# A change to a kernel

A Trainium2 kernel in raw Bass. Each change is traced through the code before it is run; then its result is given, and at the end why.

## The inputs

From the reference program:

~~~python
kernel_name = 'mk_xattn_ffn_d1_seqx_r2_6bf6b0'
~~~

The reference program's inputs, by name, type and shape:

~~~text
x: float32 [32, 512, 512]
ctx_1024: float32 [32, 512, 512]
L0_ffn_W_exp: float32 [512, 2048]
L0_ffn_b_exp: float32 [2048]
L0_ffn_up_weights: float32 [11, 1024, 2, 2]
L0_ffn_up_bias: float32 [2048]
L0_ffn_down_weights: float32 [11, 1024, 2, 2]
L0_ffn_W_con: float32 [2048, 512]
L0_ffn_b_con: float32 [512]
L0_ffn_down_bias: float32 [512]
~~~

## The kernel

This version passes the check below. Parts that the changes do not touch are left out, as marked.

~~~python
import concourse.bass as bass
from concourse import mybir
from contextlib import ExitStack
def xattn_ffn_program(nc, x_in, ctx_in, w_exp, b_exp, up_w, up_bias, down_w, w_con, b_con, down_bias, out):
    f32 = mybir.dt.float32
    f32r = mybir.dt.float32r
    i32 = mybir.dt.int32
    ALU = mybir.AluOpType
    ACT = mybir.ActivationFunctionType
    P = 128
    B, S, D = x_in.shape
    H = w_exp.shape[1]
    KD = D // P
    KH = H // P
# ... lines 15 to 21 left out
    J = 4
# ... lines 23 to 28 left out
    NM = 7
    RING = 8
    PER = NP * NM
    NX = 16
    MOVES = G * G
    XPOS = (0, 1, 4, 2, 5, 3, 6)
    XORDER = (0, 1, 3, 5, 2, 4, 6)
    W2_APART = 0
    W2_W1F = {1: 2, 2: 10, 3: 4, 4: 12, 6: 6, 7: 14}
    W2_DIRECT = {8: (0, 1), 9: (1, 0), 10: (1, 1), 11: (0, 0)}
    W2_NEXT_X = {13: 0, 14: 1, 5: 2, 12: 3}
# ... lines 40 to 46 stand in the diff
    NPRE = len(W1_ORDER)
    def token_rows(a):
        return a.rearrange("b s d -> (b s) d").rearrange("(g t j i) d -> g t i j d", g=G, t=T, j=J, i=Q)
    x_rows, ctx_rows, out_rows = token_rows(x_in), token_rows(ctx_in), token_rows(out)
    w1_dram = nc.dram_tensor("w1_products", (PER, P, 4 * P), f32, kind="Internal").ap()
    late_dram = nc.dram_tensor("w1_folded", (2, P, (NP - NPRE) * D), f32, kind="Internal").ap()
    up_dram = nc.dram_tensor("up_low_folded", (KH, P, D), f32, kind="Internal").ap()
    w2_dram = nc.dram_tensor("w2_split", (NP, P, 2, 2, D), f32, kind="Internal").ap()
    es = ExitStack()
    with es:
        def sb(name, shape, dt=f32, stack=es):
            return stack.enter_context(nc.sbuf_tensor(name, shape, dt))
        def sem(name):
            return es.enter_context(nc.semaphore(name))
        fold = ExitStack()
        wexp = sb("wexp", [P, KD, H], stack=fold)
        WT = sb("WT", [P, KH, D], stack=fold)
        wcon = sb("wcon", [P, KH, D], stack=fold)
        Z = sb("Z", [P, KH, D], stack=fold)
        HX = sb("HX", [P, 2, R, P], stack=fold)
        LX = sb("LX", [P, 2, KH, P], stack=fold)
        half = sb("half", [P, KH * P // 2], stack=fold)
        sel = sb("sel", [P, HIGH + 2, 2, P], stack=fold)
        fold.close()
        over = ExitStack()
        W1f = sb("W1f", [P, KH, KD, P], stack=over)
        w1_first = sb("w1_first", [P, 3, 2, 2 * P], f32r, stack=over)
        sb("gap_wt", [P, 20 * P], stack=over)
        csrc_a = sb("csrc_a", [P, 32 * P], f32r, stack=over)
        csrc_b = sb("csrc_b", [P, 32 * P], f32r, stack=over)
        sb("gap_wcon", [P, 80 * P], stack=over)
        parts_up = sb("parts_up", [P, 8 * P], f32r, stack=over)
        sb("gap_hx", [P, 60 * P], stack=over)
        sel_parts = sb("sel_parts", [P, 2, 2, P], f32r, stack=over)
        top_sel = sb("top_sel", [P, 4, 2, P], f32r, stack=over)
        stmp = sb("stmp", [P, 2, 4, 2 * P], stack=over)
        over.close()
        sums = ExitStack()
        sb("gap_next_x", [P, 304 * P], stack=sums)
        w2x = sb("w2x", [P, 4, 2, D], f32r, stack=sums)
        sums.close()
        folded = ExitStack()
        low_folded = sb("low_folded", [P, KH, D], stack=folded)
        folded.close()
        early = ExitStack()
        w2s = sb("w2s", [P, KH, D], f32r, stack=early)
        early.close()
        ghi = sb("ghi", [P, 2, 4, J * P], f32r)
        glo = sb("glo", [P, 2, 4, J * P], f32r)
        raw = sb("raw", [P, 2, KD, J * P])
        w1r = sb("w1r", [P, RING, 2, 2 * P], f32r)
        w2r = sb("w2r", [P, 2, 2, 2, D], f32r)
        g32 = sb("g32", [P, 4, J * P])
        st = sb("st", [P, 3, J * P])
# ... lines 101 to 109 stand in the diff
        kvT = sb("kvT", [P, D // Q, Q])
        decay = sb("decay", [P, D])
        bias_row = sb("bias_row", [P, D])
        ident = sb("ident", [P, P])
        scr = sb("scr", [P, 8 * P])
        carry = sb("carry", [P, D // Q])
# ... lines 116 to 159 left out
        ps = [es.enter_context(nc.psum_tensor(f"ps{i}", [P, 512], f32)) for i in range(8)]
        ps_a, ps_b, ps_c, ps_yb = ps[0:4]
        ps_ya = ps[4:8]
        end_bank = (ps_yb, ps_a, ps_c, ps_b)
        ps_f = ps[5:8]
# ... lines 165 to 186 left out
        coef_spread = sem("coef_spread")
# ... lines 188 to 190 left out
        yb_step = sem("yb_step")
        gelu_even_ready = sem("gelu_even_ready")
        bias_columns_ready = sem("bias_columns_ready")
        rank_matrix_ready = sem("rank_matrix_ready")
        gelu_ranked = sem("gelu_ranked")
        gelu_bias_ready = sem("gelu_bias_ready")
# ... lines 197 to 204 stand in the diff
        wsum_ready = sem("wsum_ready")
        top_spread = sem("top_spread")
        top_zeroed = sem("top_zeroed")
        top_sel_ready = sem("top_sel_ready")
        sel_padded = sem("sel_padded")
        lanes_ready = sem("lanes_ready")
# ... lines 211 to 270 left out
        FOLD = [("WT", k, "dve" if k in (1, 3) else "act") for k in range(KH)]
        FOLD += [("low_up", k, "act") for k in range(KH)]
        FOLD += [("high_up", r, "act") for r in range(12)]
        FOLD += [("bcol", 0, "act")]
        FOLD += [("high_up", r, "act") for r in range(12, R)]
        FOLD += [("turn_high", q, "act") for q in range(R // 4)]
        FOLD += [("high_dn", r, "act") for r in range(4)]
        FOLD += [("bias_low", 0, "act")]
        FOLD += [("high_dn", r, "act") for r in range(4, 8)]
        FOLD += [("bias_turn", 0, "act")]
        FOLD += [("high_dn", r, "act") for r in range(8, R - 3)]
        FOLD += [("tokens", i, "act") for i in range(2)]
# ... lines 283 to 296 stand in the diff
            who, count = kept_count[fold_at(kind, i)]
# ... lines 298 to 303 stand in the diff
        LOW_PLACE = [(0, 448), (0, 384), (0, 256), (0, 0), (1, 0), (2, 0)]
        HIGH_PLACE = [(4, 448), (4, 384), (4, 256), (4, 0)]
        LOWS = LOW - 1
        WHOLE = range(2)
        PARTED = range(LOWS - 2, LOWS)
        PARTS = len(PARTED) + 1
# ... lines 310 to 324 left out
        UP_DONE = LOWS + HIGH
        ALL_DONE = 2 * UP_DONE
# ... lines 327 to 341 left out
        def kept(kind, i, bank):
            whole = bank[:, :]
# ... lines 344 to 351 left out
            if kind == "bias_low":
                return bias_by_block, bank[0:KH, 0:P]
# ... lines 354 to 363 left out
            if kind == "tokens":
                return raw[:, i // J, :, :].rearrange("p c (g j i) -> p c g j i", g=G, j=J)[:, :, :, i % J, :],\
                    whole.rearrange("p (c g i) -> p c g i", c=KD, g=G)
            assert kind == "back"
            return wcon[:, i, :], whole
        def w2_slot(i):
            slot = W2_USE[i][0]
            if slot in W2_W1F:
                return w2s[:, W2_W1F[slot]:W2_W1F[slot] + 2, :]
            if slot in W2_DIRECT:
                par, kk = W2_DIRECT[slot]
                return w2r[:, par, kk, :, :]
            if slot == W2_APART:
                return w2s[:, 1:NP + 2:NP, :]
            return w2x[:, W2_NEXT_X[slot], :, :]
# ... lines 379 to 413 left out
        def late_source(m):
            if m < 2:
                return late_top[:, 2 * m * P:2 * (m + 1) * P]
            return late_low[:, 2 * P:4 * P] if m == NM - 1 else late_sum[:, m - 2, :]
        def late_number(p, m):
            return (p - NPRE) * NM + m + 1
        def late_in_slot(slot, before=PER):
            return len([n for n in range(NPRE * NM, before) if n % RING == slot])
# ... lines 422 to 462 left out
        def _(sp):
# ... lines 464 to 476 left out
            for k in range(KH):
                who, count = kept_count[fold_at("low_up", k)]
                sp.wait_ge(fold_kept[who], count)
# ... lines 480 to 488 left out
            sp.wait_ge(coef_spread, spread_count(1, LOWS - 1))
# ... lines 490 to 501 left out
            def store_w1(n):
                p = W1_ORDER[n]
                for g, (m0, m1) in enumerate(GROUPS):
                    sp.wait_ge(w1_lo, NG * n + g + 1)
                    sp.dma_start(w1_dram[p * NM + m0:p * NM + m1].rearrange("m p n -> p m n"),
                                 w1_stage(n, g).rearrange("p m a n -> p m (a n)").bitcast(f32))\
                      .then_inc(w1_store_of(n, g)[0], NX)
            def store_w2(i):
                k = W2_ORDER[i]
                who, count = kept_count[fold_at("low_dn", i)]
                sp.wait_ge(fold_kept[who], count)
                to, src = w2_dram[k % NP, :, k // NP], w2_slot(i)
                if W2_USE[i][0] != W2_APART:
                    to, src = to.rearrange("p a d -> p (a d)"), src.rearrange("p a d -> p (a d)")
                sp.dma_start(to, src.bitcast(f32)).then_inc(w2_stored[W2_USE[i][0]], NX)
# ... lines 517 to 524 left out
            sp.wait_ge(w1_stored[0][0], NX)
            load_w1(RING - 1, RING - 1)
            store_w1(3)
            for i in range(5):
                store_w2(i)
            def load_late(p):
# ... lines 531 to 538 stand in the diff
                sp.dma_start(late_top[:, :], late_dram[0][:, cols]).then_inc(late_loaded, NX)
                sp.dma_start(late_low[:, :], late_dram[1][:, cols]).then_inc(late_loaded, NX)
            def store_late(p, ms):
                for m in ms:
                    n = p * NM + m
                    sp.wait_ge(late_lo_ready, late_number(p, m))
                    sp.dma_start(w1_dram[n], w1r[:, n % RING, :, :].rearrange("p a n -> p (a n)").bitcast(f32))\
                      .then_inc(late_kept[n % RING], NX)
            def refill(u, p, m, last):
                n = p * NM + m + RING
                if last and n >= PER:
                    return
                if u == 0 and NPRE * NM <= n < PER:
# ... lines 552 to 554 left out
                sp.wait_ge(m_done, u * PER + (p * NM + m + 1))
# ... lines 556 to 569 left out
            def body(u, par, first, last):
# ... lines 571 to 574 left out
                for p in range(NP):
# ... lines 576 to 578 left out
                    for m in range(NM):
# ... lines 580 to 583 left out
                        if first and p >= NPRE and m == 2:
                            store_late(p, range(4, NM))
# ... lines 586 to 590 left out
                        if first and p == 0 and m in (2, 3, 4):
                            store_w2(3 + m)
                        if first and p == 0 and m == 4:
                            sp.wait_ge(fold_made, fold_at("tokens", 2 * J - 1) + 1)
                            load_tokens(kv, 0, ctx_rows, u * 2 + 2, ctx_loaded[0])
                        if first and p == 0 and m == NM - 1:
# ... lines 597 to 604 stand in the diff
                            sp.wait_ge(xlo_ready, (u + 1) * NM)
                            load_tokens(raw[:, 1, :, :], 0, ctx_rows, u * 2 + 3, ctx_loaded[1])
                        if p == 1 and m == 2 and not first:
                            store(u - 1, 1 - par)
                        if go and p == 1 and m == 5:
                            if first:
# ... lines 611 to 613 left out
                        if go and p == 4 and m < G:
                            if m == 0:
                                sp.wait_ge(xlo_ready, (u + 1) * NM)
# ... lines 617 to 632 left out
        def _(pool):
            nc.gpsimd.memset(ident[:, :], 0.0).then_inc(ident_zero, 1)
            pool.wait_ge(ident_zero, 1)
            nc.gpsimd.affine_select(out=ident[:, :], in_=ident[:, :], compare_op=ALU.not_equal, fill=1.0, base=0,
# ... lines 637 to 674 left out
            pool.wait_ge(fold_made, fold_at("low_up", KH - 1) + 1)
            nc.gpsimd.memset(top_parts[1].bitcast(f32), 0.0).then_inc(top_zeroed, 1)
            def high_matrix(dn):
                pool.wait_ge(path_product, ALL_DONE if dn else UP_DONE)
                pool.wait_ge(mask_ready, 1)
                if dn:
                    pool.wait_ge(coef_spread, ALL_DONE)
# ... lines 682 to 770 left out
            pool.wait_ge(m_done, NM - 2)
            pool.wait_ge(bias_row_ready, 1)
            add_bias(1, 1, xs[0])
            pool.wait_ge(m_done, NM)
# ... lines 775 to 787 left out
            def late_lo(p, ms):
                for m in ms:
                    slot = (p * NM + m) % RING
# ... lines 791 to 794 left out
            def body_first(x):
# ... lines 796 to 815 left out
                late_lo(NPRE + 3, range(NM))
# ... lines 817 to 828 left out
                pool.dma_start(out_rows[g, end * 2], xs[end % 2][Q * g:Q * g + Q, 0:J, :]).then_inc(last_stored, NX)
        @block.scalar
        def _(act):
            load_coefs(act, up_w, 0)
            load_top(act, up_w, 0)
            act.dma_start(bias_rows[0:KH, :], b_exp.rearrange("(k p) -> k p", p=P)).then_inc(bias_loaded, NX)
# ... lines 835 to 849 stand in the diff
            def square(u, h):
                act.wait_ge(ctx_loaded[h], (u + 1) * (G * NX))
                act.activation(ctx_rows_of(h), ctx_rows_of(h), ACT.Square).then_inc(squared, 1)
            def coefs_hi(dn, stage):
                act.wait_ge(low_loaded[dn], LOW_LOADS * NX)
                act.wait_ge(parts_zeroed[dn], 1)
                act.activation(low_part(dn, stage, 0), low_whole(dn, stage), ACT.Copy).then_inc(coef_hi, 1)
            def normalise(j):
                act.wait_ge(shift_step, 3)
                act.wait_ge(x1_ready, J)
                act.activation(kv[:, j, :], xs[0][:, j, :], ACT.Identity, bias=shift[:, 0, j:j + 1],
                               scale=rstd2[:, j:j + 1]).then_inc(xn_ready, 1)
            def weights_hi(n, groups=range(NG)):
# ... lines 863 to 866 left out
                for g in groups:
                    if g == 2:
                        act.wait_ge(wsum_ready, 4 * n + 4)
                    stored, count = w1_store_of(n, g)
                    wait(act, stored, count * NX)
                    act.activation(w1_stage(n, g)[:, :, 0, :], w1_group(n, g), ACT.Copy).then_inc(w1_hi, 1)
            def tokens_hi(u, m, first):
                if not first:
# ... lines 875 to 880 stand in the diff
                elif m == 5:
                    if first:
                        wait_kept(act, "tokens", 2 * J - 1)
                    else:
                        act.wait_ge(xT_moved[1], moved_by(u))
                else:
                    act.wait_ge(xsum_ready, u * 4 + {3: 1, 4: 2, 2: 3, 6: 4}[m])
                act.activation(xop[:, XPOS[m], 0, :, :], x_source(m), ACT.Copy).then_inc(xhi_ready, 1)
            def top_hi(dn):
                act.wait_ge(top_loaded[dn], NX)
                act.wait_ge(top_zeroed, dn + 1)
                act.activation(top_part(dn, 0), top_whole(dn), ACT.Copy).then_inc(coef_hi, 1)
            act.wait_ge(ident_ready, 1)
            act.activation(scr[:, 1016:1024], ident[:, 0:8], ACT.Gelu)
# ... lines 895 to 912 left out
            act.wait_ge(mask_ready, 1)
            for e in range(E):
                last = act.activation(HX[:, 0, :, :].rearrange("p r (k e) -> p r k e", e=E)[:, :, :, e],
                                      high_full.rearrange("p (r k) -> p r k", r=R), ACT.Copy, scale=same_e[:, e:e + 1])
            last.then_inc(high_matrix_ready, 1)
            for r in range(R):
# ... lines 919 to 926 stand in the diff
                    normalise((r - 9) // 2)
            for q in range(R // 4):
                fold_step("turn_high", q)
            weights_hi(0)
            for r in range(3):
                fold_step("high_dn", r)
            act.wait_ge(high_matrix_ready, 2)
            act.activation(rank_matrix.rearrange("p (r e) -> p r e", e=E), rank_major(ident[:, :]), ACT.Copy)\
# ... lines 935 to 947 left out
            for i in range(2):
                fold_step("tokens", i)
            for r in range(13, R):
                fold_step("high_dn", r)
            for i in range(2, J):
                fold_step("tokens", i)
            weights_hi(3)
            for q in range(KH // 4):
                fold_step("turn_low", q)
            for k in range(4):
                fold_step("back", k)
            for k in range(4, 10):
# ... lines 960 to 985 stand in the diff
                    act.activation(st[:, i, :], bank[:, :], ACT.Copy).then_inc(copied, 1)
                def gelu_summed(p, q, k):
                    act.wait_ge(h_ready, u * (NP * 3) + (p * 3 + q + 1))
                    act.activation(g32[:, q, :], g32[:, q, :], ACT.Gelu, bias=gelu_bias[:, k:k + 1])\
                       .then_inc(gelu_ready, 1)
                def gelu_direct(p, q, k):
                    act.wait_ge(m_done, u * PER + (p * NM + NM))
# ... lines 993 to 996 left out
                def round_g(p, q, n):
# ... lines 998 to 1000 left out
                    act.activation(ghi[:, p % 2, q, :], g32[:, q, :], ACT.Copy).then_inc(ghi_ready, 1)
                def late_hi(p, ms):
                    for m in ms:
                        n = p * NM + m
# ... lines 1005 to 1008 left out
                        if 2 <= m < NM - 1:
                            act.wait_ge(late_summed, 4 * (p - NPRE) + (2, 2, 3, 4)[m - 2])
                        act.activation(w1r[:, slot, 0, :], late_source(m), ACT.Copy).then_inc(late_hi_ready, 1)
                for p in range(NP):
# ... lines 1013 to 1016 left out
                    if first and p == 0:
                        tokens_hi(u, 4, True)
                    if first and p == 2:
                        square(u + 1, 1)
                    if ahead:
                        tokens_hi(u + 1, 0, False)
                    if behind:
                        tokens_hi(u, 2, False)
                        tokens_hi(u, 4, False)
                    copy(p, 1, ps_b, 2)
                    if behind:
                        tokens_hi(u, 6, False)
                    if first and p == 0:
                        for k in (W2_BEHIND, W2_BEHIND + 1):
                            fold_step("low_dn", k)
                        copy(p, 2, ps_c, 3)
                        act.wait_ge(w1_stored[0][0], NPRE // 2 * NX)
                        act.wait_ge(w1_stored[0][1], NPRE // 2 * NX)
                        tokens_hi(u, 6, True)
                        for slot in (W2_APART, 1, 2):
                            act.wait_ge(w2_stored[slot], NX)
                        act.wait_ge(gelu_ranked, 1)
                        act.activation(gelu_bias[:, :], ps_yb[:, 0:KH], ACT.Copy).then_inc(gelu_bias_ready, 1)
                        act.wait_ge(gelu_bias_ready, 1)
                    if first and p == 1:
                        act.wait_ge(w2_stored[3], 2 * NX)
                        for slot in (4, 6, 7):
                            act.wait_ge(w2_stored[slot], NX)
                    gelu_summed(p, 0, p)
                    round_g(p, 0, 1)
                    if first and p == 0:
                        for k in range(W2_BEHIND + 2, KH):
                            fold_step("low_dn", k)
                    if first and p == 1:
                        square(u + 1, 0)
                    if ahead:
                        tokens_hi(u + 1, 1, False)
                    if not (first and p == 0):
                        copy(p, 2, ps_c, 3)
                    if later:
                        late_hi(p + 1, (0, 1))
# ... lines 1058 to 1065 left out
                    if ahead:
                        tokens_hi(u + 1, 3, False)
# ... lines 1068 to 1079 left out
                    if ahead:
                        tokens_hi(u + 1, 5, False)
# ... lines 1082 to 1085 left out
        def _(dve):
# ... lines 1087 to 1097 left out
            nc.vector.reduce_sum(same_e, ident[:, :].rearrange("p (k e) -> p e k", e=E), axis=mybir.AxisListType.X)\
# ... lines 1099 to 1106 left out
            def path_products(dn, first, stages, places, full, spare, outer):
                prev = None
                for stage in range(stages):
                    n = outer << (stage + 1)
                    cur = (full if (stages - 1 - stage) % 2 == 0 else spare)[:, 0:n]
                    bank, col = places[stage]
                    dve.wait_ge(coef_spread, spread_count(dn, first + max(stage, PARTED[0] - 1)))
                    if prev is None:
                        last = nc.vector.tensor_copy(cur.rearrange("p (o a l) -> p o a l", o=outer, a=2),
                                                     spread_view(ps[bank][:, col:col + n], first, stage, outer))
                    else:
# ... lines 1118 to 1120 left out
                        for c in range(banks):
                            coef = spread_view(ps[bank + c][:, col:col + m], first, stage, outer // banks)
# ... lines 1123 to 1149 left out
            def top_products(dn):
                dve.wait_ge(path_product, spreads(dn, LOWS - 1))
                for c, bank in enumerate(TOP_PLACE[dn]):
                    dve.wait_ge(top_spread, dn * TOPS + c + 1)
                    whole, paths = LX[:, dn, 4 * c:4 * c + 4, :], half[:, 2 * c * P:2 * (c + 1) * P]
                    coef = spread_view(ps[bank][:, :], 0, LOW - 1, KH // 4)
# ... lines 1156 to 1161 left out
                    else:
                        last = path_stage(nc.vector, flat(whole), paths, coef, LOW - 1)
                last.then_inc(low_matrix_ready, 1)
            def high_products(dn):
                if dn:
                    dve.wait_ge(high_matrix_ready, 1)
# ... lines 1168 to 1177 stand in the diff
                elif FOLD[n][2] == "dve":
                    dve.wait_ge(fold_made, n + 1)
                    nc.vector.tensor_copy(*kept(kind, i, bank)).then_inc(fold_kept["dve"], 1)
            def weights_lo(n):
                for g, (m0, m1) in enumerate(GROUPS):
                    dve.wait_ge(w1_hi, NG * n + g + 1)
# ... lines 1184 to 1242 left out
            def normalise(u, h, x, j):
# ... lines 1244 to 1248 left out
                if u == 0:
# ... lines 1250 to 1253 left out
                    if h:
                        dve.wait_ge(fold_made, fold_at("tokens", j) + 1)
# ... lines 1256 to 1269 left out
            def tokens_lo(u, m):
                dve.wait_ge(xhi_ready, u * NM + (XPOS[m] + 1))
                nc.vector.tensor_tensor(out=xop[:, XPOS[m], 1, :, :], in0=x_source(m),
                                        in1=xop[:, XPOS[m], 0, :, :].bitcast(f32), op=ALU.subtract).then_inc(xlo_ready, 1)
            def token_sum(u, i, first=False):
                r11, r12 = raw[:, 0, 0:2, :], raw[:, 1, 0:2, :]
                r21, r22 = raw[:, 0, 2:4, :], raw[:, 1, 2:4, :]
                if i == 0:
                    if first:
                        wait_kept(dve, "tokens", 2 * J - 1)
                    else:
                        dve.wait_ge(xT_moved[1], moved_by(u))
                    dve.wait_ge(xlo_ready, u * NM + 1)
                if i in (1, 2, 3):
                    dve.wait_ge(xsum_ready, u * 4 + i)
                if i == 2:
                    dve.wait_ge(xlo_ready, u * NM + (XPOS[3] + 1))
                out, a, b = ((r11, r12, r11), (r12, r22, r12), (r11, r22, r11), (r21, r21, r11))[i]
                nc.vector.tensor_tensor(out=out, in0=a, in1=b, op=ALU.subtract).then_inc(xsum_ready, 1)
# ... lines 1289 to 1324 left out
            scan_chunk(1, 1, 3)
            gate(1, 1, xs[0], 0)
            weights_lo(2)
            gate(1, 1, xs[0], 1)
            gate(1, 1, xs[0], 2)
            gate(1, 1, xs[0], 3)
# ... lines 1331 to 1355 stand in the diff
                if u == 0:
                    dve.wait_ge(bias_added, 2 * J)
                nc.vector.tensor_tensor(out=x[:, j, :], in0=ps_ya[j][:, :], in1=x[:, j, :], op=ALU.add)\
                    .then_inc(ya_out, 1)
            def add_b(u, p, x, j):
                dve.wait_ge(d_done, u * (NP * 2 * J) + (p * 2 * J + 2 * j + 2))
# ... lines 1362 to 1367 left out
            def body(u, par, first, last):
# ... lines 1369 to 1374 left out
                def block_sum(p, n, bank, i, m):
                    q = (0, 1, 2)[n]
                    dve.wait_ge(m_done, u * PER + (p * NM + m + 1))
# ... lines 1378 to 1380 left out
                    nc.vector.tensor_tensor(out=by_chunk(g32[:, q, :]), in0=by_token(bank[:, :]),
# ... lines 1382 to 1387 left out
                for p in range(NP):
# ... lines 1389 to 1394 left out
                    if old:
                        tokens_lo(u, 5)
                        tokens_lo(u, 2)
                        token_sum(u, 3)
# ... lines 1399 to 1407 left out
                    if go and p == 5:
                        scan_chunk(tb, 1, 3)
                    if go and p == 6:
                        gate(tb, 1, nxt, 3)
                    block_sum(p, 0, ps_a, 0, 1)
                    take_b(p - 1, 0)
                    if old:
                        tokens_lo(u, 4)
                    if first and p == 0:
                        for k in (W2_BEHIND, W2_BEHIND + 1):
                            fold_step("low_dn", k)
                        tokens_lo(u, 6)
                    if go and p == 1 and not first:
                        scan_chunk(ta, 0, 1)
                    if go and p == 2 and first:
                        scan_chunk(ta, 0, 3)
                    if go and p == 2 and not first:
                        stats1(u + 1, 0, nxt, range(J))
                    if go and p == 3:
# ... lines 1427 to 1431 left out
                    if go and p == 6:
                        normalise(u + 1, 1, nxt, 0)
                        normalise(u + 1, 1, nxt, 1)
                    if go and p == 7:
                        tokens_lo(u + 1, 0)
                    low_part(p, 0)
                    take_b(p - 1, 1)
                    block_sum(p, 1, ps_b, 2, 4)
                    if first and p == 0:
                        for k in range(W2_BEHIND + 2, KH):
                            fold_step("low_dn", k)
                    if old:
                        tokens_lo(u, 6)
                        finish_a(u - 1, nxt, 0)
                        finish_a(u - 1, nxt, 1)
                    if go and p == 1:
                        scan_chunk(ta, 0, 0 if first else 2)
                    if go and p == 2 and first:
                        stats1(u + 1, 0, nxt, range(J))
# ... lines 1451 to 1462 left out
                    if go and p == 7:
                        token_sum(u + 1, 0)
                        tokens_lo(u + 1, 1)
                        token_sum(u + 1, 1)
# ... lines 1467 to 1485 left out
                    if go and p == 7:
                        tokens_lo(u + 1, 3)
                        token_sum(u + 1, 2)
# ... lines 1489 to 1495 left out
            def finish_end(j):
                dve.wait_ge(d_done, end * (NP * 2 * J) + ((NP - 1) * 2 * J + (3 if j < 2 else 4)))
                nc.vector.tensor_tensor(out=x_end[:, j, :], in0=ps_ya[j][:, :], in1=x_end[:, j, :], op=ALU.add)\
# ... lines 1499 to 1512 left out
        def _(pe):
            pe.wait_ge(ident_ready, 1)
            def spread(dn):
                def stage_spread(src, place, stage, choice, order):
                    rows, off, n = src_place(stage)
                    bank, col = place
                    v = src[0:rows, off:off + n].rearrange(order, o=KH, a=2, b=2)
                    for bit in range(2):
                        last = nc.tensor.matmul(ps[bank][:, col:col + n // 2], sel[0:rows, choice, bit, :],
                                                v[:, :, :, :, bit], start=(bit == 0), stop=(bit == 1))
                    last.then_inc(coef_spread, 1)
                def whole_spread(place, stage):
                    bank, col = place
                    n = 2 << stage
                    for i in range(n):
                        at = col + i * KH
                        last = nc.tensor.matmul(ps[bank][:, at:at + KH], low_lanes[dn][:, n - 2 + i, :], ident[0:KH, 0:KH],
                                                start=True, stop=True)
                    last.then_inc(coef_spread, 1)
                def parted_spread(place, stage):
                    rows, off, n = src_place(stage)
                    bank = place[0]
                    for c in range(n // 1024):
                        for bit in range(2):
                            at = off + bit * (n // 2) + c * 512
                            last = nc.tensor.matmul(ps[bank + c][:, :], sel_parts[:, stage - PARTED[0], bit, :],
                                                    low_parts[dn][:, at:at + 512],
                                                    start=(bit == 0), stop=(bit == 1))
                    last.then_inc(coef_spread, 1)
# ... lines 1542 to 1571 left out
                    pe.wait_ge(high_loaded[dn], HIGH_LOADS * NX)
                    pe.wait_ge(sel_ready, 2 * (len(PARTED) + len(PLAIN) + HIGH))
                    if dn:
                        pe.wait_ge(path_product, UP_DONE)
                    for b in stages:
                        stage_spread(high_src[dn], HIGH_PLACE[b], b, b, "q (l o a b) -> q o a l b")
# ... lines 1578 to 1586 stand in the diff
                        .then_inc(fold_made, 1)
                    return
                if kind == "bcol":
                    pe.wait_ge(bias_loaded, 4 * NX)
                    nc.tensor.transpose(bank[:, 0:2 * KH], bias_rows, ident[0:2 * KH, 0:2 * KH]).then_inc(fold_made, 1)
                    return
                if kind == "bias_low":
                    pe.wait_ge(bias_columns_ready, 2)
                    for k in range(KH):
                        last = nc.tensor.matmul(bank[0:KH, 0:P], bias_column[k // 8][:, k % 8, :], LX[:, 0, k, :],
                                                start=(k == 0), stop=(k == KH - 1))
                    last.then_inc(fold_made, 1)
                    return
                if kind == "bias_turn":
                    wait_kept(pe, "bias_low", 0)
                    nc.tensor.transpose(bank[:, 0:KH], bias_by_block, ident[0:KH, 0:KH]).then_inc(fold_made, 1)
                    return
                if kind == "low_dn":
                    k = W2_ORDER[i]
# ... lines 1606 to 1616 stand in the diff
                for c in range(4):
                    o = bank[:, c * P:(c + 1) * P]
                    block_c = slice(c * P, (c + 1) * P)
                    if kind == "WT":
                        last = nc.tensor.transpose(o, wexp[:, c, i * P:(i + 1) * P], ident[:, :])
                    elif kind == "high_up":
                        last = nc.tensor.matmul(o, Z[:, i, block_c], HX[:, 0, i, :], start=True, stop=True)
                    elif kind == "turn_high":
                        last = nc.tensor.transpose(o, HX[:, 1, 4 * i + c, :], ident[:, :])
                    elif kind == "high_dn":
                        last = nc.tensor.matmul(o, wcon[:, i, block_c], HX[:, 1, i, :], start=True, stop=True)
                    elif kind == "turn_low":
                        last = nc.tensor.transpose(o, LX[:, 1, 4 * i + c, :], ident[:, :])
                    elif kind == "tokens":
                        last = nc.tensor.transpose(o, kv[:, i % J, block_c], ident[:, :])
                    elif kind == "back":
                        last = nc.tensor.transpose(o, Zd[:, c, i * P:(i + 1) * P], ident[:, :])
                last.then_inc(fold_made, 1)
# ... lines 1635 to 1668 left out
            for r in range(R):
# ... lines 1670 to 1677 left out
                if r == R - 4:
                    for i in range(2):
                        fold_step("tokens", i)
            for i in range(2, J):
                fold_step("tokens", i)
# ... lines 1683 to 1687 left out
            for k in range(KH):
                if k == 10:
                    for i in range(J, J + 2):
                        fold_step("tokens", i)
                fold_step("back", k)
            for i in range(J + 2, 2 * J):
                fold_step("tokens", i)
            wait_kept(pe, "turn_low", KH // 4 - 1)
            def product(u, p, m, first):
                n = p * NM + m
                slot = n % RING
                if p == 0:
                    pe.wait_ge(xlo_ready, u * NM + (XPOS[m] + 1))
                if first and p >= NPRE:
                    pe.wait_ge(late_lo_ready, late_number(p, m))
                elif first and n < NM:
                    pe.wait_ge(w1_lo, NG * (NPRE - 1) + [m0 <= m < m1 for m0, m1 in GROUPS].index(True) + 1)
                else:
                    skipped = 0 if first else late_in_slot(slot)
                    pe.wait_ge(w1_loaded[slot], (u * (PER // RING) + n // RING + (slot == RING - 1) - skipped) * NX)
                if m == 0 and not (first and p == 0):
                    pe.wait_ge(gelu_ready, u * (NP * 4) + (p * 4 - 1))
                if m == 2:
                    pe.wait_ge(copied, u * (NP * 3) + (p * 3 + 1))
                if m == 3 and not (first and p == 0):
                    pe.wait_ge(h_ready, u * (NP * 3) + p * 3)
                if m == 4:
                    pe.wait_ge(copied, u * (NP * 3) + (p * 3 + 2))
                if m == 5:
                    pe.wait_ge(copied, u * (NP * 3) + (p * 3 + 3))
                if m == 6:
                    pe.wait_ge(h_ready, u * (NP * 3) + (p * 3 + 2))
                bank = (ps_b, ps_a, ps_b, ps_c, ps_b, ps_c, ps_b)[m]
                opens = m in (0, 1, 3)
                terms = [(w, v, c) for c in range(2) for w, v in ((0, 0), (0, 1), (1, 0))]
                for i, (w, v, c) in enumerate(terms):
                    last = nc.tensor.matmul(bank[:, :], w1r[:, slot, w, c * P:(c + 1) * P], xop[:, XPOS[m], v, c, :],
                                            start=(opens and i == 0), stop=(i == len(terms) - 1), skip_group_check=True)
                last.then_inc(m_done, 1)
            terms_of = ((ghi, 0), (ghi, 1), (glo, 0))
            def down_a(u, p, part, first):
                kk, js = part // 2, (0, 1) if part % 2 == 0 else (2, 3)
                q = (0, 3)[kk]
                if first and p == 0 and part == 0:
                    wait_kept(pe, "low_dn", KH - 2)
                    wait_kept(pe, "low_dn", KH - 1)
# ... lines 1734 to 1740 left out
                for j in js:
                    for i, (g, w) in enumerate(terms_of):
                        last = nc.tensor.matmul(ps_ya[j][:, :], g[:, p % 2, q, j * P:(j + 1) * P], w2r[:, p % 2, kk, w, :],
                                                start=(p == 0 and kk == 0 and i == 0),
                                                stop=(p == NP - 1 and kk == 1 and i == 2), skip_group_check=True)
# ... lines 1746 to 1757 left out
            def body(u, par, first, last):
                def before(p, part, j):
                    if p:
                        if part is not None:
                            down_a(u, p - 1, part, first)
                        else:
                            down_b(u, p - 1, j, first)
                    elif not first:
                        if part is not None:
                            down_a(u - 1, NP - 1, part, False)
# ... lines 1768 to 1787 stand in the diff
                for p in range(int(first), NP):
                    product(u, p, 0, first)
                    before(p, 0, None)
                    product(u, p, 1, first)
                    before(p, None, 0)
                    product(u, p, 2, first)
                    before(p, 1, None)
                    product(u, p, 3, first)
                    before(p, None, 1)
                    product(u, p, 4, first)
                    before(p, 2, None)
                    product(u, p, 5, first)
                    before(p, None, 2)
                    product(u, p, 6, first)
# ... lines 1802 to 1839 left out
~~~

## The check

Each version is built for the chip and then run in the instruction-level simulator with its race detector on. The run must end, and the outputs must be finite and agree with the reference within bounds. A version can fail by a data race, a semaphore race, a deadlock, NaN or inf, wrong values, a read of memory that it has not written, or a refusal by the build. The simulator fills memory that was never written with NaN and refuses most reads of bytes that still belong to an earlier tile. The race detector takes semaphore waits and drains, with what follows from them, as order. Queue order serves between TensorE's matmuls and transposes, except in the row-tile case below; on another engine it does not order a compute instruction's write after an earlier compute instruction's read, whatever the distance. It also counts as data races, when nothing orders them, two engines on one PSUM bank and 32-partition quadrant, reads included; two matmuls from different row tiles of one tiling mode into one bank and quadrant; and two Pool instructions in which different Q7 cores both read or both write the same 16 partitions, the cores being counted from each operand's start partition. A wait on an engine's compute instruction covers its earlier compute instructions. Most reads of SBUF or PSUM bytes last written under another tensor's name are refused, padding included.

## Change 1, to the kernel above

~~~diff
--- before.py
+++ after.py
@@ -40,7 +40,7 @@
     W2_SLOTS = 15
     W2_ORDER = (2, 3, 4, 5, 6, 7, 12, 13, 8, 1, 9, 0, 14, 15, 10, 11)
     W2_USE = [(i, 0) for i in range(14)] + [(3, 1), (14, 0)]
-    W2_BEHIND = 12
+    W2_BEHIND = 10
     GROUPS = ((0, 2), (6, 7), (2, 6))
     NG = len(GROUPS)
     W1_ORDER = (1, 2, 3, 0)
@@ -101,9 +101,6 @@
         late_top = sb("late_top", [P, D])
         xop = sb("xop", [P, NM, 2, 2, J * P], f32r)
         xs1 = sb("x1", [P, 2 * J, D])
-        minus = ExitStack()
-        neg_ident = sb("neg_ident", [P, P], f32r, stack=minus)
-        minus.close()
         late_low = sb("late_low", [P, D])
         xs = [sb("x0", [P, 2 * J, D]), xs1]
         kv = sb("kv", [P, J, D])
@@ -197,8 +194,6 @@
         fold_made = sem("fold_made")
         fold_kept = {"act": sem("fold_kept_act"), "dve": sem("fold_kept_dve")}
         hi_split = sem("hi_split")
-        neg_ident_ready = sem("neg_ident_ready")
-        hi_taken = sem("hi_taken")
         bias_row_ready = sem("bias_row_ready")
         high_loaded = [sem("high_up_loaded"), sem("high_dn_loaded")]
         HIGH_LOADS = KH - 1
@@ -283,14 +278,14 @@
         FOLD += [("high_dn", r, "act") for r in range(R - 3, R)]
         FOLD += [("tokens", i, "act") for i in range(2, J)]
         FOLD += [("turn_low", q, "act") for q in range(KH // 4)]
+        BACK = len(FOLD)
         FOLD += [("back", k, "act") for k in range(10)]
         FOLD += [("tokens", i, "act") for i in range(J, J + 2)]
-        FOLD += [("back", k, "act") for k in range(10, KH)]
-        FOLD += [("tokens", i, "act") for i in range(J + 2, 2 * J)]
-        FOLD += [("low_dn", k, "split" if k % 2 else "act") for k in range(KH)]
+        FOLD += [("back", k, "dve" if k in (11, 13) else "act") for k in range(10, KH)]
+        FOLD += [("tokens", i, "dve") for i in range(J + 2, 2 * J)]
+        FOLD += [("low_dn", k, "dve") for k in range(KH)]
         kept_count, kept_so_far = [], {"act": 0, "dve": 0}
         for _, _, who in FOLD:
-            who = "dve" if who == "split" else who
             kept_so_far[who] += 1
             kept_count.append((who, kept_so_far[who]))
         def wait_kept(eng, kind, i):
@@ -298,6 +293,12 @@
             eng.wait_ge(fold_kept[who], count)
         def fold_at(kind, i):
             return [(a, b) for a, b, _ in FOLD].index((kind, i))
+        def fold_bank(n):
+            if n < BACK:
+                return ps_f[n % 3]
+            return (ps_ya[0], *(ps_f[(BACK + i) % 3] for i in range(3)))[(n - BACK) % 4]
+        def fold_before(n):
+            return n - 3 if n < BACK else n - 4
         def src_place(stage):
             n = 4 * KH << stage
             return (P // 2) >> stage, n - 4 * KH, n
@@ -531,8 +532,6 @@
                 if p == NPRE:
                     sp.wait_ge(late_stored, 2 * NX)
                     sp.wait_ge(gelu_bias_ready, 1)
-                    wait_kept(sp, "low_dn", KH - 2)
-                    wait_kept(sp, "low_dn", KH - 1)
                 else:
                     sp.wait_ge(late_lo_ready, late_number(p, 0) - 1)
                 cols = slice((p - NPRE) * D, (p - NPRE + 1) * D)
@@ -597,8 +596,8 @@
                             sp.wait_ge(w1_stored[1][1], NPRE // 2 * NX)
                         refill(u, p, m, last)
                         if first and p == 0 and m >= NM - 2:
-                            store_w2(W2_BEHIND + 2 * (m - NM + 2))
-                            store_w2(W2_BEHIND + 2 * (m - NM + 2) + 1)
+                            store_w2(KH - 4 + 2 * (m - NM + 2))
+                            store_w2(KH - 4 + 2 * (m - NM + 2) + 1)
                         if first and p == 1 and m < 4:
                             store_w2(8 + m)
                         if go and p == int(first) and m == (2 if first else NM - 1):
@@ -835,15 +834,11 @@
             act.dma_start(bias_rows[KH:2 * KH, :], up_bias.rearrange("(k p) -> k p", p=P)).then_inc(bias_loaded, NX)
             def fold_step(kind, i):
                 n = fold_at(kind, i)
-                bank = ps_f[n % 3]
+                bank = fold_bank(n)
                 if kind == "low_dn":
                     act.wait_ge(fold_made, n + 1)
                     w2_space_free(act, i)
                     act.activation(w2_slot(i)[:, 0, :], bank[:, :], ACT.Copy).then_inc(hi_split, 1)
-                    if i % 2:
-                        act.wait_ge(hi_taken, i // 2 + 1)
-                        act.activation(w2_slot(i - 1)[:, 1, :], ps_f[(n - 1) % 3][:, :], ACT.Copy)\
-                           .then_inc(fold_kept["act"], 1)
                 elif FOLD[n][2] == "act":
                     act.wait_ge(fold_made, n + 1)
                     act.activation(*kept(kind, i, bank), ACT.Copy).then_inc(fold_kept["act"], 1)
@@ -875,6 +870,7 @@
                     act.wait_ge(m_done, u * PER + (m + 1 - NM))
                 if m in (0, 1):
                     if first:
+                        act.wait_ge(fold_made, fold_at("back", KH - 1) + 1)
                         wait_kept(act, "tokens", J - 1)
                     else:
                         act.wait_ge(xT_moved[0], moved_by(u))
@@ -919,8 +915,6 @@
                 fold_step("high_up", r)
                 if r == 6:
                     square(0, 1)
-                    act.wait_ge(coef_spread, ALL_DONE)
-                    act.activation(neg_ident[:, :], ident[:, :], ACT.Copy, scale=-1.0).then_inc(neg_ident_ready, 1)
                 if r == 11:
                     fold_step("bcol", 0)
                 if r in (9, 11, 13, 15):
@@ -960,26 +954,22 @@
                 fold_step("back", k)
             for i in range(J, J + 2):
                 fold_step("tokens", i)
-            for k in range(10, KH):
+            for k in (10, 12, 14, 15):
                 fold_step("back", k)
-            for i in range(J + 2, 2 * J):
-                fold_step("tokens", i)
             tokens_hi(0, 0, True)
+            tokens_hi(0, 1, True)
             for k in range(2):
                 fold_step("low_dn", k)
-            tokens_hi(0, 1, True)
+            tokens_hi(0, 3, True)
             for k in range(2, 4):
                 fold_step("low_dn", k)
-            for k in range(4, 6):
-                fold_step("low_dn", k)
-            tokens_hi(0, 3, True)
-            for k in range(6, 8):
-                fold_step("low_dn", k)
             tokens_hi(0, 5, True)
-            for k in range(8, W2_BEHIND):
+            for k in range(4, 7):
                 fold_step("low_dn", k)
             act.wait_ge(w1_stored[0][2], NPRE // 2 * NX)
             tokens_hi(0, 2, True)
+            for k in range(7, W2_BEHIND):
+                fold_step("low_dn", k)
             def body(u, par, first, last):
                 def copy(p, i, bank, m):
                     act.wait_ge(m_done, u * PER + (p * NM + m + 1))
@@ -1168,10 +1158,8 @@
                 path_products(dn, LOWS, HIGH, HIGH_PLACE, high_full, high_half, R)
             def fold_step(kind, i):
                 n = fold_at(kind, i)
-                bank = ps_f[n % 3]
+                bank = fold_bank(n)
                 if kind == "low_dn":
-                    if i % 2 == 0:
-                        return
                     dve.wait_ge(hi_split, i + 1)
                     nc.vector.tensor_tensor(out=w2_slot(i)[:, 1, :], in0=bank[:, :], in1=w2_slot(i)[:, 0, :].bitcast(f32),
                                             op=ALU.subtract).then_inc(fold_kept["dve"], 1)
@@ -1331,25 +1319,29 @@
             weights_lo(3)
             for j in range(J):
                 normalise(0, 1, xs[0], j)
+            for k in (11, 13):
+                fold_step("back", k)
+            for i in range(J + 2, 2 * J):
+                fold_step("tokens", i)
             tokens_lo(0, 0)
+            tokens_lo(0, 1)
+            token_sum(0, 0, first=True)
             for k in range(2):
                 fold_step("low_dn", k)
-            tokens_lo(0, 1)
+            token_sum(0, 1)
             for k in range(2, 4):
                 fold_step("low_dn", k)
-            token_sum(0, 0, first=True)
+            tokens_lo(0, 3)
+            token_sum(0, 2)
             for k in range(4, 6):
                 fold_step("low_dn", k)
-            token_sum(0, 1)
-            tokens_lo(0, 3)
+            tokens_lo(0, 5)
             for k in range(6, 8):
-                fold_step("low_dn", k)
-            tokens_lo(0, 5)
-            token_sum(0, 2)
-            for k in range(8, W2_BEHIND):
                 fold_step("low_dn", k)
             tokens_lo(0, 2)
             token_sum(0, 3)
+            for k in range(8, W2_BEHIND):
+                fold_step("low_dn", k)
             tokens_lo(0, 4)
             def finish_a(u, x, j):
                 dve.wait_ge(d_done, u * (NP * 2 * J) + ((NP - 1) * 2 * J + (5 if j < 2 else 7)))
@@ -1578,9 +1570,9 @@
                 return low, high, top
             def fold_step(kind, i):
                 n = fold_at(kind, i)
-                bank = ps_f[n % 3]
-                if n >= 3:
-                    who, count = kept_count[n - 3]
+                bank = fold_bank(n)
+                if n >= 3 and n != BACK:
+                    who, count = kept_count[fold_before(n)]
                     pe.wait_ge(fold_kept[who], count)
                 if kind == "low_up":
                     nc.tensor.matmul(bank[:, :], LX[:, 0, i, :], WT[:, i, :], start=True, stop=True)\
@@ -1606,11 +1598,6 @@
                     wait_kept(pe, "back", k)
                     nc.tensor.matmul(bank[:, :], LX[:, 1, k, :], wcon[:, k, :], start=True, stop=True)\
                         .then_inc(fold_made, 1)
-                    if i % 2:
-                        pe.wait_ge(neg_ident_ready, 1)
-                        pe.wait_ge(hi_split, i)
-                        nc.tensor.matmul(ps_f[(n - 1) % 3][:, :], neg_ident[:, :], w2_slot(i - 1)[:, 0, :],
-                                         start=False, stop=True, skip_group_check=True).then_inc(hi_taken, 1)
                     return
                 if kind == "tokens":
                     pe.wait_ge(xn_ready, i + 1)
@@ -1768,20 +1755,25 @@
                         else:
                             down_b(u - 1, NP - 1, j, False)
                 if first:
-                    for k in range(W2_BEHIND - 2):
+                    for k in range(4):
                         fold_step("low_dn", k)
                     product(u, 0, 0, first)
-                    for k in (W2_BEHIND - 2, W2_BEHIND - 1):
+                    for k in range(4, 6):
                         fold_step("low_dn", k)
-                    for m in (1, 2, 3):
-                        product(u, 0, m, first)
+                    product(u, 0, 1, first)
+                    for k in range(6, W2_BEHIND):
+                        fold_step("low_dn", k)
+                    product(u, 0, 2, first)
+                    for k in (W2_BEHIND, W2_BEHIND + 1):
+                        fold_step("low_dn", k)
+                    product(u, 0, 3, first)
                     pe.wait_ge(rank_matrix_ready, 1)
                     pe.wait_ge(gelu_even_ready, 1)
                     nc.tensor.matmul(ps_yb[:, 0:KH], rank_matrix, gelu_even, start=True, stop=True).then_inc(gelu_ranked, 1)
-                    for k in (W2_BEHIND, W2_BEHIND + 1):
+                    for k in range(W2_BEHIND + 2, W2_BEHIND + 4):
                         fold_step("low_dn", k)
                     product(u, 0, 4, first)
-                    for k in range(W2_BEHIND + 2, KH):
+                    for k in range(W2_BEHIND + 4, KH):
                         fold_step("low_dn", k)
                     for m in (5, 6):
                         product(u, 0, m, first)
~~~

### Trace

1. The hunks, in order.
- `W2_BEHIND` 12→10, an index shared by the ACT and DVE loops and the PE body.
- `neg_ident` (SBUF, in a closed stack) goes, with semaphores `neg_ident_ready` and `hi_taken`.
- FOLD: `BACK` is added. back 11 and 13, tokens 6 and 7, and all low_dn become "dve".
- `fold_bank` and `fold_before`: four banks from `BACK` on (ps[4] added), reuse distance 4.
- SP: `load_late(NPRE)` loses two low_dn waits. `store_w2` is re-indexed as `KH - 4 + ...`.
- ACT: the copy of the even low part goes, tokens_hi gains a `fold_made` wait, and the order changes.
- DVE: every low_dn is subtracted here, back 11/13 and tokens 6/7 are copied here, and the order changes.
- PE: the `neg_ident` matmul goes. low_dn is spread between the products of p=0.

2. Sizes. `W2_ORDER` has 16 entries, so KH=16 and H=2048. Four blocks per 512 columns give D=512 and KD=4. `range(13, R)` against R-3 gives R=16, and J=4, NP=8.

3. SBUF map, in units of P floats from the common base (the closed stacks give their bytes back).
- Fold stack: wexp 0-64, WT 64-128, wcon 128-192, Z 192-256, HX 256-288, LX 288-320.
- Lasting: ghi 0-32, glo 32-64, raw 64-96, w1r 96-128, w2r 128-160, g32 160-176, st 176-188, late_top 188-192, xop 192-304, xs1 from 304.
- `gap_next_x` is 304*P, so that w2x lies on xs1. This confirms the sum.
- Hence st[0], st[1], st[2] are wcon[12], wcon[13], wcon[14], g32[q] is wcon[8+q], and late_top is wcon[15].

4. Does removing `neg_ident` move anything? `minus.close()` preceded `late_low`, so it held late_low's own bytes. No address shifts.

5. Bank rotation. n=BACK takes ps[4]. n=BACK+1 takes ps_f[BACK%3], last used by BACK-3, and `fold_before` gives n-4 = BACK-3. BACK+2 and BACK+3 match BACK-2 and BACK-1. BACK+4 returns to ps[4] and waits for BACK. low_dn 0 is BACK+20, in ps[4], and waits for BACK+16 (back 14). low_dn 15 is BACK+35 and waits for low_dn 11. At n=BACK nothing is waited for. The printed earlier users of ps[4] are the `HIGH_PLACE` spreads, whose reads come before HX[:,1], which the high_dn matmuls need. Other users of ps[4] may stand in omitted lines.

6. Keep counts. ACT runs back 0-9, tokens 4,5, then back 10,12,14,15. DVE runs WT 1,3, back 11,13, tokens 6,7, then low_dn in order. Both follow FOLD order, so the counts name the right steps. A low_dn keep is the DVE subtract behind `hi_split >= i+1`, so it also covers ACT's read of the bank.

7. Do readers of raw that wait for tokens 7 (now a DVE count) still cover tokens 4 and 5, written by ACT? PE's tokens 6 is BACK+18 and waits for BACK+14 (back 12, ACT), which follows tokens 4,5. DVE's copy of tokens 6 waits for that transpose. The chain holds.

8. Token splits. ACT: hi0, hi1, ld0-1, hi3, ld2-3, hi5, ld4-6, hi2, ld7-9. DVE: lo0, lo1, sum0, ld0-1, sum1, ld2-3, lo3, sum2, ld4-5, lo5, ld6-7, lo2, sum3, ld8-9, lo4. hi3 needs xsum 1, given before DVE's ld0. hi2 needs xsum 3, given before ld4. ld7 on DVE needs hi_split 8, which ACT gives after hi2. There is no cycle here. sum2 overwrites r11 behind xlo_ready 3. xop on Z is written only after back 15, by the new `fold_made` wait.

9. low_dn reads wcon[:, k] with `k = W2_ORDER[i]`, and these bytes are reused by st and g32 in p=0. The new PE order is ld0-3, product 0, ld4-5, product 1, ld6-9, product 2, ld10-11, product 3, rank matmul, ld12-13, product 4, ld14-15. ld6 reads wcon[12], ld7 wcon[13], ld12 wcon[14], ld13 wcon[15].

10. Is the copy into st[0] safe against ld6? ACT has run ld0-9 before the body, each with `act.wait_ge(fold_made, n + 1)`. That orders the PE reads of wcon[12] and wcon[13] before st[0] and st[1] are written. Closed.

11. Is the copy into st[2] safe against ld12? ACT's p=0 lines are printed in full: `copy(p, 1, ps_b, 2)`, `for k in (W2_BEHIND, W2_BEHIND + 1): fold_step("low_dn", k)`, `copy(p, 2, ps_c, 3)`. The loop is now ld10 and ld11; it was ld12 and ld13. `copy` waits only for m_done 4, which product 3 raises, then writes `st[:, 2, :]`, bytes 184-188, i.e. wcon[14]. The largest fold_made ACT has seen is that of ld11.

12. On PE, ld12 comes after product 3 and the rank matmul: `nc.tensor.matmul(bank[:, :], LX[:, 1, k, :], wcon[:, k, :], ...)` with k=14. Its waits are the keep of ld8 on DVE and the keep of back 14. Neither follows or precedes the ACT copy in a way that orders the two. `rank_matrix_ready` and `gelu_even_ready` are not raised by that copy. So m_done 4 releases an ACT write of wcon[14]'s bytes while PE has still to read them. Under the old constant, ACT passed fold_made for ld12 first.

13. Could another wait save it? product 5 waits for copied 3, but it stands after ld12, so it only orders the copy before product 5. Nothing makes the copy wait for ld12 or ld12 for the copy. Had the copy landed first, ld12 would read bytes written under the name st.

14. Other reuse. block_sum 0 writes g32[0] (wcon[8]) after DVE's ld8. block_sum 1 writes g32[1] (wcon[9]) after DVE's ld10. block_sum 2's g32[2] (wcon[10], ld14) follows DVE's ld12-15. late_top on wcon[15] depends on where `load_late(NPRE)` is called, which is left out. If it follows p=0, the `store_w2` waits cover it.

15. Deadlock. ld14 and ld15 need the keeps of ld10 and ld11, which DVE gives before block_sum 1. product 4 needs copied 2 and xlo 6. product 5 needs copied 3. None of these waits for a later PE step.

16. Weighing. The step 11-12 fault exists on every schedule as an unordered pair: ACT's write of st[2] against PE's read of wcon[14]. PE is likely to read close behind product 3, so the values may even survive, but the race detector sees no order. A refused read under another name is the second possibility, if ACT lands first. The forecast is a data race.

Verdict before the run: it fails with a data race (chance of passing: 4 in 100).

### Result

The version read memory that it had not written, or went out of bounds.

~~~text
RuntimeError: Attempt to read data for sbuf tensor wcon (id: 8) accessed memory that's potentially conflicting with
  - st (line 58, 
~~~

## Trying a fix

Steps 11 and 12 found it: the message's `wcon` is `wcon[14]`, read by low_dn 12, and `st` is `st[2]`; the message is cut after line 58. ACT needs low_dn 12's `fold_made`; `late_top` on `wcon[15]` likewise needs low_dn 13's.

~~~diff
--- before.py
+++ after.py
@@ -533,4 +533,5 @@
                     sp.wait_ge(late_stored, 2 * NX)
                     sp.wait_ge(gelu_bias_ready, 1)
+                    sp.wait_ge(fold_made, fold_at("low_dn", W2_BEHIND + 3) + 1)
                 else:
                     sp.wait_ge(late_lo_ready, late_number(p, 0) - 1)
@@ -1020,4 +1021,5 @@
                         for k in (W2_BEHIND, W2_BEHIND + 1):
                             fold_step("low_dn", k)
+                        act.wait_ge(fold_made, fold_at("low_dn", W2_BEHIND + 2) + 1)
                         copy(p, 2, ps_c, 3)
                         act.wait_ge(w1_stored[0][0], NPRE // 2 * NX)
~~~

ACT now writes `st[2]` only after PE has read `wcon[14]`. PE reaches low_dn 12 without `copied` 3: it needs DVE's keep of low_dn 8 and the rank matrix, both earlier. The SP wait is weaker than the two removed keeps, so a new deadlock is unlikely there. The main risk is a second fault in omitted lines, such as another user of `ps_ya[0]` or of overlaid bytes. Chance of passing: 77 in 100.

The patched version passed the check.

The run confirms that the check accepts `act.wait_ge(fold_made, ...)` ahead of the copy; the patched version was not run on a chip. That wait cures the fault and gives up any overlap of ACT's copy with the rank matmul ahead of low_dn 12. The SP wait guesses at the left-out call of `load_late`: "likewise needs" is unproven, and neither hunk was tested alone. low_dn 12 also follows `gelu_even_ready`.

## Why change 1 failed

The deciding rule is in the check: most reads of bytes last written under another tensor's name are refused. Under the old constant, 12, ACT passed `fold_made` for low_dn 12 and 13 before `copy(p, 2, ps_c, 3)`, which protected the bytes that `wcon[14]` shares with `st[2]`. PE issues low_dn 12 after the rank matmul in both versions; the change took ACT's wait for it from ahead of the copy to behind it.

The result on a chip could be wrong. The Trainium skill's overview calls unsynced access by independent engines a real hazard, and a late read would multiply by product sums. Not run on a chip.

The trace in hindsight. Steps 11 to 13 reached the pair, and they hold. Step 11's "printed in full" goes only for the lines from one copy to the next; lines 1013 to 1016, earlier in the same loop, are left out. Step 16 went wrong in choosing how it shows: "PE is likely to read close behind product 3, so the values may even survive", with the refused read ranked second. That took too little account of what PE still has to pass before low_dn 12.

The printed body puts `pe.wait_ge(rank_matrix_ready, 1)`, `pe.wait_ge(gelu_even_ready, 1)` and the rank matmul between product 3 and low_dn 12. Low_dn 12 itself waits for DVE's keep of low_dn 8. ACT's copy, once low_dn 11 is split, waits only for `m_done` 4. Step 13 had already written down the other outcome: "ld12 would read bytes written under the name st". The check's sentence on another tensor's name turns that order into a refused read, not a reported data race.

Which of these delays decided it is not shown. Step 14 left `late_top` open because the call of `load_late(NPRE)` is not printed. The patched version adds a wait there, and its pass does not show whether that wait was needed.

To carry over. When a constant that divides an engine's loop moves one of its waits behind a write into overlaid bytes, check that the write is still ordered after the last read of those bytes, even where the reading engine's order has not changed. Then count what stands before the late read, because if the write lands first the check may refuse the read by name.
